# A change to a kernel

A Trainium2 kernel in raw Bass. Each change is traced through the code before it is run; then its result is given, and at the end why.

## The inputs

From the reference program:

~~~python
kernel_name = 'mk_vit_tower_cls_d2_tok_img512_r4_4c1adf'
~~~

The reference program's inputs, by name, type and shape:

~~~text
x: float32 [64, 3, 224, 224]
cls_tok: float32 [1, 1, 128]
L0_tok_W_main: float32 [64, 768]
L0_tok_b_main: float32 [64]
L0_tok_W_sx: float32 [16, 768]
L0_tok_b_sx: float32 [16]
L0_tok_W_sy: float32 [16, 768]
L0_tok_b_sy: float32 [16]
L0_tok_ln_g: float32 [128]
L0_tok_ln_b: float32 [128]
L0_attn_f_in_w: float32 [512, 128]
L0_attn_f_conv_w: float32 [256, 4]
L0_attn_f_conv_b: float32 [256]
L0_attn_f_xproj_w: float32 [40, 256]
L0_attn_f_dt_w: float32 [256, 8]
L0_attn_f_dt_b: float32 [256]
L0_attn_f_A_log: float32 [256, 16]
L0_attn_f_D: float32 [256]
L0_attn_f_out_w: float32 [128, 256]
L0_attn_b_in_w: float32 [512, 128]
L0_attn_b_conv_w: float32 [256, 4]
L0_attn_b_conv_b: float32 [256]
L0_attn_b_xproj_w: float32 [40, 256]
L0_attn_b_dt_w: float32 [256, 8]
L0_attn_b_dt_b: float32 [256]
L0_attn_b_A_log: float32 [256, 16]
L0_attn_b_D: float32 [256]
L0_attn_b_out_w: float32 [128, 256]
L0_attn_ln_f_g: float32 [128]
L0_attn_ln_f_b: float32 [128]
L0_attn_ln_b_g: float32 [128]
L0_attn_ln_b_b: float32 [128]
L0_attn_ln_ff_g: float32 [128]
L0_attn_ln_ff_b: float32 [128]
L0_attn_ffn_w1: float32 [512, 128]
L0_attn_ffn_b1: float32 [512]
L0_attn_ffn_w2: float32 [128, 512]
L0_attn_ffn_b2: float32 [128]
L0_ffn_router_w: float32 [11, 128]
L0_ffn_W1: float32 [6, 128, 341]
L0_ffn_b1: float32 [6, 341]
L0_ffn_W2: float32 [6, 341, 128]
L0_ffn_b2: float32 [6, 128]
L1_attn_weights_real: float32 [128, 128, 64]
L1_attn_weights_imag: float32 [128, 128, 64]
L1_ffn_Wa: float32 [3, 160, 160]
L1_ffn_ba: float32 [3, 160]
L1_ffn_Ws: float32 [3, 160, 160]
L1_ffn_bs: float32 [3, 160]
~~~

## The kernel

This version passes the check below. Parts that the changes do not touch are left out, as marked.

~~~python
from collections import namedtuple
from contextlib import ExitStack
import concourse.bass as bass
from concourse import mybir
import numpy as np
F32 = mybir.dt.float32
BF16 = mybir.dt.bfloat16
F32R = mybir.dt.float32r
ALU = mybir.AluOpType
ACT = mybir.ActivationFunctionType
AXX = mybir.AxisListType.X
P = 128
# ... lines 13 to 19 left out
PADL = L + 3
XP = PAIR * PADL
CH = 6
NS = 16
TAPS = 4
R = 8
# ... lines 26 to 28 left out
NPART = 11
MODES = 64
MB = 4
RING = 4
# ... lines 33 to 42 left out
class Signal:
    def __init__(self, ctx, nc, name, per=1, unit=1):
        self.sem = ctx.enter_context(nc.semaphore(name))
# ... lines 46 to 48 left out
    def at(self, n, j=None):
        return (n * self.per + 2 * self.per + (self.per if j is None else j)) * self.unit
class Shared:
    pass
def signals(ctx, nc, prefix, **per):
    made = [Signal(ctx, nc, f"{prefix}_{k}", v) for k, v in per.items()]
    return namedtuple("Signals", list(per))(*made)
def col(S, name, i=0):
    a = COLS[name][0] + i
    return S.cols[:, a:a + 1]
def in_stages(eng, G, lead, step):
    for n in range(-lead, 0):
        step(n, n // 2, n % 2, lambda k: n + k >= 0)
    whole = (G - lead) // 2
    with eng.Fori(0, whole) as i:
        for p in range(2):
            step(2 * i + p, i, p, lambda k: True)
    for n in range(2 * whole, G):
        step(n, n // 2, n % 2, lambda k: n + k < G)
def setup(nc, S, I):
    with ExitStack() as ctx:
# ... lines 70 to 76 stand in the diff
        w2 = ctx.enter_context(nc.sbuf_tensor("su_w2", [P, FF * D], F32))
        in_w = ctx.enter_context(nc.sbuf_tensor("su_in_w", [P, 2, 2 * D], F32))
        taps = ctx.enter_context(nc.sbuf_tensor("su_taps", [P, 2, TAPS, 2 * D], F32))
        sel = ctx.enter_context(nc.sbuf_tensor("su_sel", [96, 2 * NS], F32))
        ps = ctx.enter_context(nc.psum_tensor("su_ps", [P, 8, 512], F32))
        block = ctx.enter_context(nc.Block())
        loads = [(S.center[:], I.center), (S.mean[:], I.mean), (S.ident[:], I.ident), (sel[:], I.sel),
                 (S.cols[:], I.cols), (out_w[:], I.out_w), (w2[:], I.ffn_w2), (in_w[:], I.in_w_x), (taps[:], I.taps),
                 (S.zw[:], I.in_w_z), (S.xpw[:], I.xproj), (S.dtw[96:96 + R], I.dt_w), (S.w1[:], I.ffn_w1)]
        @block.sync
        def _(sp):
            for dst, src in loads:
                sp.dma_start(dst, src).then_inc(loaded, 16)
        @block.tensor
        def _(pe):
            pe.wait_ge(loaded, 16 * len(loads))
            for d in range(2):
                for half in range(2):
                    nc.tensor.matmul(ps[:, 0, (2 * d + half) * D:(2 * d + half + 1) * D],
                                     out_w[:, d, half * D:(half + 1) * D], S.center[:], start=True, stop=True)
# ... lines 97 to 103 left out
        def _(act):
            act.wait_ge(loaded, 16 * len(loads))
            nc.scalar.activation(S.sel[:], sel[:], ACT.Copy)
# ... lines 107 to 118 left out
        def _(dve):
# ... lines 120 to 131 left out
            parts = S.xpw[:, :, :, 0:96].rearrange("p d h (part bc s) -> p (d h) part bc s", part=3, bc=2)
# ... lines 133 to 149 left out
def tokens(nc, S, I):
    G = S.G
    M = NPATCH - GRID
    with ExitStack() as ctx:
# ... lines 154 to 157 left out
        sq, rec, nrm = (work[:, x * 2 * T:(x + 1) * 2 * T].rearrange("q (p t) -> q p t", p=2) for x in range(3))
# ... lines 159 to 163 left out
        wload = ctx.enter_context(nc.semaphore("tk_wload"))
        wfold_pe = ctx.enter_context(nc.semaphore("tk_wfold_pe"))
        wfold = ctx.enter_context(nc.semaphore("tk_wfold"))
        wlow = ctx.enter_context(nc.semaphore("tk_wlow"))
        cleared = ctx.enter_context(nc.semaphore("tk_cleared"))
        s = signals(ctx, nc, "tk", high=CH, low=CH, shifted=4 * CH, tok=CH, sq=1, var=1, log=1, rec=1, nrm=1, h=1,
                    cen=1, sq2=1, var2=1, log2=1, rec2=1, x=1)
# ... lines 171 to 189 left out
        def _(pe):
            for sig in (s.tok, s.var, s.cen, s.var2):
                sig.seed(pe)
# ... lines 193 to 202 left out
            def chunk(n, p, c):
                acc = tok_ps[:, p, 0:TP]
                if c == 0:
                    pe.wait_ge(s.nrm.sem, s.nrm.at(n - 2))
# ... lines 207 to 214 left out
            def step(n, i, p, live):
                for c in range(CH):
# ... lines 217 to 223 left out
                    if live(1) and c == 4:
                        pe.wait_ge(s.h.sem, s.h.at(n + 1))
                        pe.wait_ge(s.x.sem, s.x.at(n - 1))
                        nc.tensor.matmul(cen_ps[:, 1 - p, 0:T], S.center[:], S.h[:, bass.ds((n + 1) * T, T)],
                                         start=True, stop=True).then_inc(s.cen.sem, 1)
# ... lines 229 to 234 left out
        def _(act):
            for sig in (s.high, s.sq, s.log, s.rec, s.sq2, s.log2, s.rec2):
                sig.seed(act)
# ... lines 238 to 244 left out
            def step(n, i, p, live):
# ... lines 246 to 250 left out
                if live(0):
                    act.wait_ge(s.nrm.sem, s.nrm.at(n))
                    inverse_root(n, p, T, s.var2, s.log2, s.rec2)
                for c in range(CH):
                    if live(3):
# ... lines 256 to 259 left out
                        nc.scalar.activation(ph[:, c], pix[:, 1 - p, c], ACT.Copy).then_inc(s.high.sem, 1)
# ... lines 261 to 263 left out
                    if live(1) and c == 4:
                        act.wait_ge(s.cen.sem, s.cen.at(n + 1))
# ... lines 266 to 269 left out
        def _(pool):
            s.low.seed(pool)
            def step(n, i, p, live):
                if live(3):
                    for c in range(CH):
# ... lines 275 to 277 left out
                        nc.gpsimd.tensor_tensor(pl[:, c], pix[:, 1 - p, c], ph[:, c], ALU.subtract)\
# ... lines 279 to 281 left out
        def _(dve):
            for sig in (s.shifted, s.nrm, s.h, s.x):
                sig.seed(dve)
# ... lines 285 to 287 left out
            for k in range(3 * CH):
# ... lines 289 to 291 left out
                nc.vector.tensor_tensor(wl[:, k], bank_of(k), wh[:, k], ALU.subtract).then_inc(wlow, 1)
# ... lines 293 to 302 left out
            def normalize(n, p):
                dve.wait_ge(s.rec.sem, s.rec.at(n))
                nc.vector.scalar_tensor_tensor(out=nrm[:, p, 0:TP], in0=tok_ps[:, p, 0:TP], scalar=S.tok_bias_c[:],
                                               in1=rec[:, p, 0:TP], op0=ALU.add, op1=ALU.mult)\
                    .then_inc(s.nrm.sem, 1)
                dve.wait_ge(s.nrm.sem, s.nrm.at(n))
                nc.vector.tensor_scalar(images(S.h[:, bass.ds(n * T, T)])[:, :, 1:L], images(nrm[:, p, 0:TP]),
                                        col(S, "tok_g"), col(S, "tok_b"), ALU.mult, ALU.add).then_inc(s.h.sem, 1)
            def step(n, i, p, live):
                for c in range(CH):
                    if live(3):
                        shift(n + 3, c)
                    if live(0) and c == 0:
                        dve.wait_ge(s.rec2.sem, s.rec2.at(n))
                        nc.vector.tensor_tensor(images(S.X[:, bass.ds(n * XP, XP)])[:, :, 3:PADL],
                                                images(cen_ps[:, p, 0:T]), images(rec[:, p]), ALU.mult)\
                            .then_inc(s.x.sem, 1)
                    if live(1) and c == 1:
                        normalize(n + 1, 1 - p)
            in_stages(dve, G, LEAD, step)
def mamba(nc, S, I):
    G = S.G
    with ExitStack() as ctx:
        def sb(name, shape, dt=F32):
            return ctx.enter_context(nc.sbuf_tensor(f"mb_{name}", shape, dt))
        xflip = sb("xflip", [P, XP])
        xc = sb("xc", [P, 2, 2, T])
# ... lines 330 to 336 stand in the diff
        dt = sb("dt", [P, 2, 2, T])
        dtx = sb("dtx", [P, 2, 2, T])
        bs = sb("bs", [P, RING, T])
        db = sb("db", [P, 2, 2, T])
        da = sb("da", [P, RING, 2, T])
        hst = sb("hst", [P, 2, 2, T])
        hc = sb("hc", [P, 2, 2, T])
        yd = sb("yd", [P, 2, T])
        cg = sb("cg", [P, 2, T])
        sq = sb("sq", [P, T])
        h2 = sb("h2", [P, T])
        gl3 = sb("gl3", [P, T])
        ps = ctx.enter_context(nc.psum_tensor("mb_ps", [P, 8, 512], F32))
        b_ps, c_ps, y_ps, proj_ps, post_ps = ps[:, 0:2], ps[:, 2:4], ps[:, 4:6], ps[:, 6], ps[:, 7]
# ... lines 351 to 357 stand in the diff
        cen, cgd, sqd, var, log, rec, nrm = (
            [Signal(ctx, nc, f"mb_{x}{w}") for w in ("f", "b", "ff", "x")]
            for x in ("cen", "cg", "sq", "var", "log", "rec", "nrm"))
        block = ctx.enter_context(nc.Block())
        def images(ap):
            return ap.rearrange("q (b t) -> q b t", b=PAIR)
        gl = [rest[:, 0], rest[:, 1], images(xflip[:])[:, :, 3:PADL], gl3[:]]
        def x_of(n):
            return images(S.X[:, bass.ds(n * XP, XP)])
        def h_of(n):
            return S.h[:, bass.ds(n * T, T)]
        def before(which, n, last):
            if which == LN_X:
                return (LN_FF, n) if last else (LN_F, n + 1)
            return {LN_F: (LN_FF, n - 1), LN_B: (LN_X, n - 1), LN_FF: (LN_B, n)}[which]
        def following(n, d):
            return (n, 1) if d == 0 else (n + 1, 0)
        def preceding(n, d):
            return (n - 1, 1) if d == 0 else (n, 0)
        def later(n, d, k, steps, ahead):
# ... lines 378 to 381 left out
        def _(pe):
            for sig in (s.conv, s.z, s.xp, s.dtp, s.bb, s.cb, s.ys, s.up, *cen, *var):
                sig.seed(pe)
            def conv(n, d, half, taps):
                xin = x_of(n) if d == 0 else images(xflip[:])
                bank = post_ps if half else proj_ps
                if 0 in taps:
                    if half:
                        w = LN_X if d else LN_FF
                        pe.wait_ge(log[w].sem, log[w].at(n - 2))
                    elif d:
                        pe.wait_ge(s.dx.sem, s.dx.at(n, 2))
                        pe.wait_ge(s.flip.sem, s.flip.at(n))
                    else:
                        pe.wait_ge(s.gl.sem, s.gl.at(n - 2))
# ... lines 397 to 401 left out
            def gate(n, d, half, ahead):
                if half:
                    pe.wait_ge(s.zr.sem, s.zr.at(n, 2 * d + 1))
                elif ahead:
                    a, e = following(n, d)
                    pe.wait_ge(s.xb.sem, s.xb.at(a, 2 * e + 1))
                else:
                    pe.wait_ge(s.gl.sem, s.gl.at(n - 1))
                nc.tensor.matmul(proj_ps[:, 0:T], S.zw[:, d, half * D:(half + 1) * D], x_of(n)[:, :, 3:PADL],
                                 start=True, stop=True).then_inc(s.z.sem, 1)
            def project(n, d, k, gated=None):
                if k < 4:
                    conv(n, d, k // 2, [2 * (k % 2), 2 * (k % 2) + 1])
                elif k == 6:
                    if gated:
                        pe.wait_ge(s.zr.sem, s.zr.at(gated[0], 2 * gated[1] + 2))
                    pe.wait_ge(s.xc.sem, s.xc.at(n, d + 1))
                    for half in range(2):
                        mm = nc.tensor.matmul(proj_ps[0:96 + R, 0:T], S.xpw[:, d, half, :], xc[:, d, half],
                                              start=(half == 0), stop=(half == 1))
                    mm.then_inc(s.xp.sem, 1)
                elif k in (8, 9):
                    half = k - 8
                    if half == 0:
                        pe.wait_ge(s.dtr.sem, s.dtr.at(n, d + 1))
                        pe.wait_ge(s.res1.sem, s.res1.at(n, d + 1))
                    else:
                        pe.wait_ge(s.dx.sem, s.dx.at(n, 2 * d + 1))
                    nc.tensor.matmul(proj_ps[:, 0:T], S.dtw[96:96 + R, d, half * D:(half + 1) * D], dtr,
# ... lines 431 to 437 stand in the diff
            def spread_c(n, d, k):
                pe.wait_ge(s.hc.sem, s.hc.at(n, NS * d + k - 1))
                nc.tensor.matmul(c_ps[:, k % 2, 0:T], S.sel[:, NS + k:NS + k + 1].to_broadcast([96, D]), bc[:, d], start=True, stop=True)\
                    .then_inc(s.cb.sem, 1)
            def add(n, d, k):
                if k == 0:
                    pe.wait_ge(s.yd.sem, s.yd.at(n, 2 * d))
                pe.wait_ge(s.hc.sem, s.hc.at(n, NS * d + k + 1))
                for half in range(2):
                    mm = nc.tensor.matmul(y_ps[:, half, 0:T], S.ident[:], hc[:, k % 2, half], start=(k == 0),
                                          stop=(k == NS - 1))
                mm.then_inc(s.ys.sem, 1)
            def variance(which, n):
                pe.wait_ge(sqd[which].sem, sqd[which].at(n))
                nc.tensor.matmul(post_ps[:, 0:T], S.mean[:], sq[:], start=True, stop=True).then_inc(var[which].sem, 1)
            def free_bank(which, n, last=False):
                w, m = before(which, n, last)
# ... lines 455 to 462 stand in the diff
                for half in range(2):
                    nc.tensor.matmul(post_ps[:, 0:T], S.woc[:, (2 * d + half) * D:(2 * d + half + 1) * D], zs[:, d, half],
                                     start=(half == 0), stop=False)
                nc.tensor.matmul(post_ps[:, 0:T], S.ident[:], x_of(n)[:, :, 3:PADL], start=False, stop=True)\
                    .then_inc(cen[LN_F + d].sem, 1)
            def up(n, k, last):
                if k == 0:
                    free_bank(LN_FF, n)
                    pe.wait_ge(s.h2.sem, s.h2.at(n))
                elif k > 1:
                    pe.wait_ge(s.gl.sem, s.gl.at(n, k - 1))
                elif last:
                    pe.wait_ge(s.zr.sem, s.zr.at(n, 4))
                else:
                    pe.wait_ge(s.dx.sem, s.dx.at(n + 1, 4))
                bank = proj_ps if k % 2 else post_ps
                nc.tensor.matmul(bank[:, 0:T], S.w1[:, k * D:(k + 1) * D], h2[:], start=True, stop=True)\
                    .then_inc(s.up.sem, 1)
            def down(n, chunks):
                if 0 in chunks:
                    pe.wait_ge(s.gl.sem, s.gl.at(n, FF - 1))
                    nc.tensor.matmul(post_ps[:, 0:T], S.center[:], h2[:], start=True, stop=False)
                for k in chunks:
                    pe.wait_ge(s.gl.sem, s.gl.at(n, k + 1))
                    mm = nc.tensor.matmul(post_ps[:, 0:T], S.w2c[:, k * D:(k + 1) * D], gl[k], start=False,
                                          stop=(k == FF - 1))
                if FF - 1 in chunks:
                    mm.then_inc(cen[LN_FF].sem, 1)
            def center(n, last=False):
                free_bank(LN_X, n, last)
                pe.wait_ge(s.hn.sem, s.hn.at(n))
                nc.tensor.matmul(post_ps[:, 0:T], S.center[:], h_of(n), start=True, stop=True).then_inc(cen[LN_X].sem, 1)
            def forward_norm(n, k, ahead):
                if k == 6:
                    out_project(n, 0, ahead)
                elif k == 8:
                    variance(LN_F, n)
            def feed_forward(n, k, last=False):
                if k == 6:
                    out_project(n, 1, ahead=not last)
                elif k == 8:
                    variance(LN_B, n)
                elif k == 12:
                    for j in range(FF):
                        up(n, j, last)
                elif k == 13:
                    down(n, [0, 1])
                elif k == 14:
                    down(n, [2, 3])
                elif k == 15 and last:
                    variance(LN_FF, n)
            def expert_norm(n, k, last=False):
                if k == 0 and not last:
                    variance(LN_FF, n)
                elif k == 9:
                    center(n, last)
                elif k == 11:
                    variance(LN_X, n)
            def unit(n, d, first=False, ahead=True, late=True):
                for k in range(NS):
                    if k == 0 and not first:
                        add(*preceding(n, d), NS - 1)
# ... lines 525 to 534 left out
                    elif d == 1:
                        if late:
                            expert_norm(n - 1, k)
                        forward_norm(n, k, ahead)
                    if k > 0:
                        add(n, d, k - 1)
            for k in range(NS):
                project(0, 0, k)
            spread_b(0, 0, 0)
            spread_b(0, 0, 1)
            spread_b(0, 0, 2)
            spread_c(0, 0, 0)
            unit(0, 0, first=True)
            unit(0, 1, late=False)
            with pe.Fori(1, G - 1) as n:
                unit(n, 0)
                unit(n, 1)
            unit(G - 1, 0)
            unit(G - 1, 1, ahead=False)
            add(G - 1, 1, NS - 1)
            for k in range(NS):
                feed_forward(G - 1, k, last=True)
            for k in range(NS):
# ... lines 558 to 564 stand in the diff
                act.wait_ge(s.conv.sem, s.conv.at(n - 1))
                act.wait_ge(cen[LN_FF].sem, cen[LN_FF].at(n - 2))
                nc.scalar.activation(images(xflip[:])[:, :, PADL - 1:2:-1], x_of(n)[:, :, 3:PADL], ACT.Copy)\
                    .then_inc(s.flip.sem, 1)
            def silu_parts(n, d, half, kind):
                i = 2 * d + half + 1
                bank = post_ps if half and kind == "conv" else proj_ps
                if kind == "conv":
                    act.wait_ge(s.conv.sem, s.conv.at(n, i))
                    act.wait_ge(s.poly.sem, s.poly.at(n, 5 * d))
                    nc.scalar.activation(v[:, half], bank[:, 0:T], ACT.Tanh, bias=S.conv_b_half[:, d, half:half + 1],
                                         scale=0.5).then_inc(s.th.sem, 1)
                    act.wait_ge(s.yd.sem, s.yd.at(n - 1, 2 * d + 2))
                    act.wait_ge(s.dtx.sem, s.dtx.at(n - 1, d + 1))
                    nc.scalar.activation(xc[:, d, half], bank[:, 0:T], ACT.Identity, bias=col(S, f"conv_b{d}", half))\
                        .then_inc(s.xb.sem, 1)
                else:
                    act.wait_ge(s.z.sem, s.z.at(n, i))
                    act.wait_ge(s.dt.sem, s.dt.at(n, d + 1))
                    nc.scalar.activation(mag[:, half], bank[:, 0:T], ACT.Tanh, scale=0.5).then_inc(s.zt.sem, 1)
                    act.wait_ge(cen[LN_F + d].sem, cen[LN_F + d].at(n - 1))
                    nc.scalar.activation(zs[:, d, half], bank[:, 0:T], ACT.Copy).then_inc(s.zr.sem, 1)
            def project(n, d, k, gated=None):
                if k in (2, 4):
                    silu_parts(n, d, k // 2 - 1, "conv")
                elif k == 7:
                    act.wait_ge(s.xp.sem, s.xp.at(n, d + 1))
                    act.wait_ge(s.dtp.sem, s.dtp.at(n, 2 * d))
                    act.wait_ge(cen[LN_FF].sem, cen[LN_FF].at(n - 2))
# ... lines 594 to 608 stand in the diff
                    if gated:
                        act.wait_ge(s.zs.sem, s.zs.at(gated[0], gated[1] + 1))
                    nc.scalar.activation(mag[:], dt[:, d], ACT.Abs).then_inc(s.mag.sem, 1)
                    act.wait_ge(s.mag.sem, s.mag.at(n, d + 1))
                    act.wait_ge(s.db.sem, s.db.at(n - 1, NS * (d + 1)))
                    nc.scalar.activation(dtx[:, d], mag[:], ACT.Exp, scale=-1.0).then_inc(s.u.sem, 1)
                    act.wait_ge(s.u.sem, s.u.at(n, d + 1))
                    nc.scalar.activation(mag[:], dtx[:, d], ACT.Ln, bias=S.past_edge[:], scale=1.0 / (1.0 + EDGE))\
                        .then_inc(s.logw.sem, 1)
            def dt_in(n, d, half):
                act.wait_ge(s.dtp.sem, s.dtp.at(n, 2 * d + half + 1))
                act.wait_ge(s.da.sem, s.da.at(n - 1, 2 * NS * (d + 1)))
                nc.scalar.activation(dt[:, d, half], proj_ps[:, 0:T], ACT.Identity, bias=col(S, f"dt_b{d}", half))\
                    .then_inc(s.dx.sem, 1)
            def copy_b(n, d, k):
                j = NS * d + k + 1
                act.wait_ge(s.bb.sem, s.bb.at(n, j))
                act.wait_ge(s.db.sem, s.db.at(n, j - RING))
                nc.scalar.activation(bs[:, k % RING], b_ps[:, k % 2, 0:T], ACT.Copy).then_inc(s.bs.sem, 1)
            def decay(n, d, k):
# ... lines 629 to 631 left out
                for half in range(2):
                    nc.scalar.activation(images(da[:, k % RING, half])[:, :, 1:L], images(dt[:, d, half])[:, :, 1:L],
                                         ACT.Exp, scale=S.neg_a[:, d, half, k:k + 1]).then_inc(s.da.sem, 1)
            def squares(which, n, last=False):
                act.wait_ge(cen[which].sem, cen[which].at(n))
                w, m = before(which, n, last)
                act.wait_ge(nrm[w].sem, nrm[w].at(m))
                if which == LN_F:
                    act.wait_ge(s.hn.sem, s.hn.at(n - 1))
                elif which == LN_B:
                    act.wait_ge(nrm[LN_X].sem, nrm[LN_X].at(n - 1))
# ... lines 643 to 645 left out
                if which in (LN_F, LN_B):
                    nc.scalar.activation(g, post_ps[:, 0:T], ACT.Copy,
                                         scale=S.g_half[:, which:which + 1]).then_inc(cgd[which].sem, 1)
                elif which == LN_FF:
                    nc.scalar.activation(g, post_ps[:, 0:T], ACT.Identity, bias=S.ffn_b2_cg[:],
                                         scale=col(S, "ff_g")).then_inc(cgd[which].sem, 1)
                else:
                    nc.scalar.activation(g, post_ps[:, 0:T], ACT.Copy).then_inc(cgd[which].sem, 1)
                if which == LN_FF:
                    nc.scalar.activation(sq[:], post_ps[:, 0:T], ACT.Square, bias=S.ffn_b2_c[:])\
                        .then_inc(sqd[which].sem, 1)
                else:
                    nc.scalar.activation(sq[:], post_ps[:, 0:T], ACT.Square).then_inc(sqd[which].sem, 1)
            def inverse_root(which, n):
                act.wait_ge(var[which].sem, var[which].at(n))
                nc.scalar.activation(sq[:], post_ps[:, 0:T], ACT.Ln, bias=S.eps[:]).then_inc(log[which].sem, 1)
                act.wait_ge(log[which].sem, log[which].at(n))
                nc.scalar.activation(sq[:], sq[:], ACT.Exp, scale=-0.5).then_inc(rec[which].sem, 1)
            def forward_norm(n, k):
                if k == 7:
                    squares(LN_F, n)
                elif k == 9:
                    inverse_root(LN_F, n)
            def feed_forward(n, k, last=False):
                if k == 7:
                    squares(LN_B, n)
                elif k == 9:
                    inverse_root(LN_B, n)
# ... lines 674 to 680 stand in the diff
                        bank = proj_ps if j % 2 else post_ps
                        act.wait_ge(s.up.sem, s.up.at(n, j + 1))
                        src = images(bank[:, 0:T]) if j == 2 else bank[:, 0:T]
                        nc.scalar.activation(gl[j], src, ACT.Gelu_apprx_tanh, bias=col(S, "ffn_b1", j))\
                            .then_inc(s.gl.sem, 1)
                    act.preload_act_table_set(LOG_EXP)
                elif k == 15:
                    squares(LN_FF, n)
                    if last:
                        inverse_root(LN_FF, n)
            def expert_norm(n, k, last=False):
                if k == 1 and not last:
                    inverse_root(LN_FF, n)
                elif k == 10:
                    squares(LN_X, n, last)
                elif k == 12:
                    inverse_root(LN_X, n)
            def unit(n, d, first=False, ahead=True, late=True):
                for k in range(NS):
                    for state in later(n, d, k, 2, ahead):
# ... lines 701 to 711 left out
                    elif d == 1:
# ... lines 713 to 715 left out
                    if d == 1 and ahead and k == 13:
                        flip(n + 1)
                    if k >= NS - 2 and ahead:
                        decay(*following(n, d), k + 2 - NS)
            act.wait_ge(cleared, 2)
            flip(0)
            for k in range(NS):
                if k == 6:
                    act.preload_act_table_set(LOG_EXP)
                project(0, 0, k)
            for k in range(2):
                copy_b(0, 0, k)
                decay(0, 0, k)
            unit(0, 0, first=True)
            unit(0, 1, late=False)
            with act.Fori(1, G - 1) as n:
                unit(n, 0)
                unit(n, 1)
            unit(G - 1, 0)
            unit(G - 1, 1, ahead=False)
            for k in range(NS):
                feed_forward(G - 1, k, last=True)
            for k in range(NS):
# ... lines 739 to 752 stand in the diff
            def drive(n, d, k):
                j = NS * d + k + 1
                if k == 0:
                    pool.wait_ge(s.dtx.sem, s.dtx.at(n, d + 1))
                pool.wait_ge(s.bs.sem, s.bs.at(n, j))
                pool.wait_ge(s.st.sem, s.st.at(n, j - 2))
                nc.gpsimd.tensor_tensor(db[:, k % 2], dtx[:, d], bs[:, k % RING].unsqueeze(1).to_broadcast([P, 2, T]),
                                        ALU.mult).then_inc(s.db.sem, 1)
            def gate(n, d):
                pool.wait_ge(s.yd.sem, s.yd.at(n, 2 * d + 2))
                pool.wait_ge(s.zs.sem, s.zs.at(n, d + 1))
                nc.gpsimd.tensor_tensor(zs[:, d], yd[:], zs[:, d], ALU.mult).then_inc(s.yz.sem, 1)
            def norm(which, n):
                g = cg[:, which % 2]
                pool.wait_ge(rec[which].sem, rec[which].at(n))
                if which == LN_X:
                    nc.gpsimd.tensor_tensor(x_of(n)[:, :, 3:PADL], images(g), images(sq[:]), ALU.mult)\
                        .then_inc(nrm[which].sem, 1)
                else:
                    nc.gpsimd.tensor_tensor(g, g, sq[:], ALU.mult).then_inc(nrm[which].sem, 1)
            def unit(n, d, first=False, ahead=True, late=True):
                for k in range(NS):
# ... lines 775 to 778 left out
                    if k == 2 and d == 1 and late:
                        norm(LN_FF, n - 1)
                    if k == 2 and not first:
                        gate(*preceding(n, d))
# ... lines 783 to 793 left out
                unit(n, 1)
            unit(G - 1, 0)
            unit(G - 1, 1, ahead=False)
            gate(G - 1, 1)
            for which in (LN_B, LN_FF, LN_X):
                norm(which, G - 1)
        @block.vector
        def _(dve):
            for sig in (s.bc1, s.res1, s.relu, s.poly, s.dt, s.xc, s.zs, s.st, s.hc, s.yd, s.h2, s.hn, s.sums):
                sig.seed(dve)
            def project(n, d, k):
                step = lambda i: s.poly.at(n, 5 * d + i)
                if k == 5:
                    dve.wait_ge(s.xb.sem, s.xb.at(n, 2 * d + 2))
                    dve.wait_ge(s.th.sem, s.th.at(n, 2 * d + 2))
                    nc.vector.scalar_tensor_tensor(out=xc[:, d], in0=v[:], scalar=1.0, in1=xc[:, d], op0=ALU.add,
                                                   op1=ALU.mult).then_inc(s.xc.sem, 1)
                elif k == 7:
                    dve.wait_ge(s.xp.sem, s.xp.at(n, d + 1))
                    dve.wait_ge(s.cb.sem, s.cb.at(n - 1, NS * (d + 1)))
# ... lines 814 to 821 stand in the diff
                    dve.wait_ge(s.u.sem, s.u.at(n, d + 1))
                    nc.vector.tensor_scalar(v[:], dtx[:, d], EDGE, None, ALU.min).then_inc(s.poly.sem, 1)
                    dve.wait_ge(s.poly.sem, step(1))
                    dve.wait_ge(s.logw.sem, s.logw.at(n, d + 1))
                    nc.vector.scalar_tensor_tensor(out=dtx[:, d], in0=v[:], scalar=-4.0 / 3.0, in1=v[:],
                                                   op0=ALU.add, op1=ALU.mult).then_inc(s.poly.sem, 1)
                    dve.wait_ge(s.mag.sem, s.mag.at(n, d + 1))
                    nc.vector.tensor_scalar(dt[:, d], dt[:, d], 0.0, None, ALU.max).then_inc(s.relu.sem, 1)
                elif k == 12:
                    dve.wait_ge(s.poly.sem, step(2))
                    nc.vector.scalar_tensor_tensor(out=dtx[:, d], in0=dtx[:, d], scalar=2.0, in1=v[:],
                                                   op0=ALU.add, op1=ALU.mult).then_inc(s.poly.sem, 1)
                    dve.wait_ge(s.poly.sem, step(3))
                    nc.vector.scalar_tensor_tensor(out=dtx[:, d], in0=dtx[:, d], scalar=-4.0, in1=v[:],
                                                   op0=ALU.add, op1=ALU.mult).then_inc(s.poly.sem, 1)
                elif k == 13:
                    dve.wait_ge(s.relu.sem, s.relu.at(n, d + 1))
                    nc.vector.scalar_tensor_tensor(out=mag[:], in0=mag[:], scalar=0.0, in1=dt[:, d],
                                                   op0=ALU.max, op1=ALU.add).then_inc(s.poly.sem, 1)
                    dve.wait_ge(s.poly.sem, step(5))
                    nc.vector.scalar_tensor_tensor(out=dt[:, d], in0=dtx[:, d], scalar=-0.25, in1=mag[:],
                                                   op0=ALU.mult, op1=ALU.add).then_inc(s.dt.sem, 1)
            def scan(n, d, k):
                j = NS * d + k + 1
                dve.wait_ge(s.db.sem, s.db.at(n, j))
                dve.wait_ge(s.hc.sem, s.hc.at(n, j - 2))
                dve.wait_ge(s.da.sem, s.da.at(n, 2 * j))
                nc.vector.tensor_tensor_scan(hst[:, k % 2].rearrange("q h t -> q (h t)"),
                                             da[:, k % RING].rearrange("q h t -> q (h t)"),
                                             db[:, k % 2].rearrange("q h t -> q (h t)"), 0.0, ALU.mult, ALU.add)\
# ... lines 852 to 859 left out
            def skip(n, d):
                dve.wait_ge(s.ys.sem, s.ys.at(n, NS * (d + 1)))
                dve.wait_ge(s.yz.sem, s.yz.at(n, d))
# ... lines 863 to 868 left out
            def half_sum(n):
                dve.wait_ge(nrm[LN_F].sem, nrm[LN_F].at(n))
                dve.wait_ge(nrm[LN_B].sem, nrm[LN_B].at(n))
                dve.wait_ge(cen[LN_FF].sem, cen[LN_FF].at(n - 1))
                nc.vector.scalar_tensor_tensor(out=h2[:], in0=cg[:, 0], scalar=S.b_half[:], in1=cg[:, 1],
                                               op0=ALU.add, op1=ALU.add).then_inc(s.h2.sem, 1)
            def residual(n):
                dve.wait_ge(nrm[LN_FF].sem, nrm[LN_FF].at(n))
                nc.vector.scalar_tensor_tensor(out=h_of(n), in0=cg[:, LN_FF % 2], scalar=col(S, "ff_b"), in1=h_of(n),
                                               op0=ALU.add, op1=ALU.add).then_inc(s.hn.sem, 1)
            def token_sums(n):
                dve.wait_ge(nrm[LN_X].sem, nrm[LN_X].at(n))
                nc.vector.tensor_reduce(S.sums[:, bass.ds(n * PAIR, PAIR)], x_of(n)[:, :, 3:PADL], AXX, ALU.add)\
                    .then_inc(s.sums.sem, 1)
            def unit(n, d, first=False, ahead=True, late=True):
                for k in range(NS):
                    scan(n, d, k)
                    if k == 1 and not first:
                        skip(*preceding(n, d))
# ... lines 888 to 891 left out
                    elif not first:
                        read_out(*preceding(n, d), NS - 1)
                    if k != 7 and ahead:
                        project(*following(n, d), k)
                    if k == 6:
                        dve.wait_ge(s.zr.sem, s.zr.at(n, 2 * d + 2))
                        dve.wait_ge(s.zt.sem, s.zt.at(n, 2 * d + 2))
                        nc.vector.scalar_tensor_tensor(out=zs[:, d], in0=mag[:], scalar=1.0, in1=zs[:, d], op0=ALU.add,
# ... lines 900 to 906 left out
            nc.vector.memset(da[:], 0.0).then_inc(cleared, 1)
# ... lines 908 to 922 left out
def route(nc, S, I):
    B = S.B
    with ExitStack() as ctx:
# ... lines 926 to 928 left out
        lg, pr, eq, rest, one, two, sel = (sb(x, [B, NPART]) for x in ("lg", "pr", "eq", "rest", "one", "two", "sel"))
# ... lines 930 to 932 left out
        loaded = ctx.enter_context(nc.semaphore("rt_loaded"))
        logits = ctx.enter_context(nc.semaphore("rt_logits"))
        shifted = ctx.enter_context(nc.semaphore("rt_shifted"))
        expd = ctx.enter_context(nc.semaphore("rt_exp"))
        chosen = ctx.enter_context(nc.semaphore("rt_chosen"))
        turned = ctx.enter_context(nc.semaphore("rt_turned"))
        copied = ctx.enter_context(nc.semaphore("rt_copied"))
        spread = ctx.enter_context(nc.semaphore("rt_spread"))
        step = ctx.enter_context(nc.semaphore("rt_dve_step"))
# ... lines 942 to 964 left out
        def _(dve):
# ... lines 966 to 974 left out
            v.tensor_scalar(lg[:], eq[:], sc[:, 0:1], None, ALU.subtract).then_inc(shifted, 1)
# ... lines 976 to 978 left out
            then(v.tensor_scalar(rest[:], pr[:], sc[:, 2:3], None, ALU.mult))
            for hot, c in ((one, 3), (two, 4)):
                then(v.tensor_reduce(sc[:, c:c + 1], rest[:], AXX, ALU.max))
                then(v.scalar_tensor_tensor(out=eq[:], in0=rest[:], scalar=sc[:, c:c + 1], in1=keys[:],
# ... lines 983 to 985 left out
                if hot is one:
                    then(v.scalar_tensor_tensor(out=rest[:], in0=one[:], scalar=-2.0, in1=rest[:],
# ... lines 988 to 1004 left out
def experts(nc, S, I):
    G = S.G
    N = EXP * EC
    HELD = 6
    LEAD = 4
    with ExitStack() as ctx:
# ... lines 1011 to 1015 left out
        gh, gl = sb("gh", [P, HELD, T]), sb("gl", [P, HELD, T])
        up_ps = ctx.enter_context(nc.psum_tensor("ex_up_ps", [P, HELD, 512], F32))
        out_ps = ctx.enter_context(nc.psum_tensor("ex_out_ps", [P, 2, 512], F32))
        w_high = ctx.enter_context(nc.semaphore("ex_w_high"))
        w_low = ctx.enter_context(nc.semaphore("ex_w_low"))
# ... lines 1021 to 1036 left out
        def _(pe):
            for sig in (s.up, s.down):
                sig.seed(pe)
# ... lines 1040 to 1051 left out
            def down(n, c):
# ... lines 1053 to 1058 left out
                three(out_ps[:, e % 2, 0:T], w2h[:, w], w2l[:, w], gh[:, c % HELD], gl[:, c % HELD], part == 0,
                      part == EC - 1).then_inc(s.down.sem, 1)
            def group(n, p, first=False):
                for c in range(N):
# ... lines 1063 to 1065 left out
                    elif not first:
# ... lines 1067 to 1077 left out
        def _(act):
            s.gelu.seed(act)
            s.xh.seed(act)
            def split_x(n, p):
                act.wait_ge(s.up.sem, s.up.at(n - 2))
                xn = S.X[:, bass.ds(n * XP, XP)].rearrange("q (b t) -> q b t", b=PAIR)[:, :, 3:PADL]
                nc.scalar.activation(xh[:, p].rearrange("q (b t) -> q b t", b=PAIR), xn, ACT.Copy).then_inc(s.xh.sem, 1)
# ... lines 1085 to 1092 left out
            nc.scalar.activation(w1h[:], S.mw1[:], ACT.Copy).then_inc(w_high, 1)
            split_x(0, 0)
            nc.scalar.activation(w2h[:], S.mw2[:], ACT.Copy).then_inc(w_high, 1)
            in_pairs(act, group)
        @block.gpsimd
        def _(pool):
            for sig in (s.xl, s.low01):
                sig.seed(pool)
            def split_x(n, p):
# ... lines 1102 to 1105 left out
                nc.gpsimd.tensor_tensor(halves(xl[:, p]), xn, halves(xh[:, p]), ALU.subtract).then_inc(s.xl.sem, 1)
            def group(n, p, ahead):
                for c in range(N):
                    if c % EC < 2:
                        pool.wait_ge(s.high.sem, s.high.at(n, c + 1))
                        pool.wait_ge(s.down.sem, s.down.at(n, c + 1 - HELD))
                        nc.gpsimd.tensor_tensor(gl[:, c % HELD], g[:, c % HELD], gh[:, c % HELD], ALU.subtract)\
                            .then_inc(s.low01.sem, 1)
                    elif c == N // 2 + 2 and ahead:
# ... lines 1115 to 1118 left out
        def _(dve):
            for sig in (s.added, s.biased, s.high, s.low2):
                sig.seed(dve)
# ... lines 1122 to 1136 left out
            def group(n, p, ahead, first=False):
                for c in range(N):
# ... lines 1139 to 1141 left out
                    if c % EC == 2:
                        dve.wait_ge(s.high.sem, s.high.at(n, c + 1))
                        nc.vector.tensor_tensor(gl[:, c % HELD], g[:, c % HELD], gh[:, c % HELD], ALU.subtract)\
                            .then_inc(s.low2.sem, 1)
                    k = c - LEAD - 1
                    if k % EC == EC - 1:
                        if k >= 0:
                            add(n, k // EC)
                        elif not first:
                            add(n - 1, EXP + k // EC)
            for w, (raw, high, low) in enumerate(((S.mw1, w1h, w1l), (S.mw2, w2h, w2l))):
                dve.wait_ge(w_high, w + 1)
                nc.vector.tensor_tensor(low[:], raw[:], high[:], ALU.subtract).then_inc(w_low, 1)
# ... lines 1155 to 1161 left out
def spectrum(nc, S, I):
    G, B = S.G, S.B
    L2 = L - P
    with ExitStack() as ctx:
# ... lines 1166 to 1172 left out
        loaded = ctx.enter_context(nc.semaphore("sp_loaded"))
        s = signals(ctx, nc, "sp", cen=1, sq=1, var=1, log=1, rec=1, y=1, turn=2, yt=2, freq=2, q=2)
# ... lines 1175 to 1181 left out
        def _(pe):
            for sig in (s.cen, s.var, s.turn, s.freq):
                sig.seed(pe)
            pe.wait_ge(loaded, 32)
            def center(n, p):
                pe.wait_ge(s.y.sem, s.y.at(n - 2))
                nc.tensor.matmul(cen_ps[:, p, 0:T], S.center[:], S.h[:, bass.ds(n * T, T)], start=True, stop=True)\
                    .then_inc(s.cen.sem, 1)
# ... lines 1190 to 1224 left out
        def _(act):
            for sig in (s.sq, s.log, s.rec, s.q):
                sig.seed(act)
            act.preload_act_table_set(LOG_EXP)
            def squares(n, p):
                act.wait_ge(s.cen.sem, s.cen.at(n))
# ... lines 1231 to 1238 left out
            def store(n):
                for b in range(PAIR):
                    act.wait_ge(s.freq.sem, s.freq.at(n, b + 1))
                    nc.scalar.activation(Qv[:, :, :, bass.ds(n * PAIR + b, 1)],
                                         f_ps[:, b, 0:3 * MODES].rearrange("q (c m o) -> q c m o", c=3, o=1), ACT.Copy)\
# ... lines 1244 to 1257 left out
        def _(dve):
            for sig in (s.y, s.yt):
                sig.seed(dve)
# ... lines 1261 to 1271 left out
def mix(nc, S, I):
    B = S.B
# ... lines 1274 to 1315 left out
def finish(nc, S, I, out):
    G = S.G
    with ExitStack() as ctx:
# ... lines 1319 to 1323 left out
        sq, rec, nrm, res = (sb(x, [P, 2, T]) for x in ("sq", "rec", "nrm", "res"))
        t_ps, i_ps, cen_ps, var_ps = (ctx.enter_context(nc.psum_tensor(f"fi_{x}", [P, 2, 512], F32))
                                      for x in ("t_ps", "i_ps", "cen_ps", "var_ps"))
        loaded = ctx.enter_context(nc.semaphore("fi_loaded"))
        s = signals(ctx, nc, "fi", of=1, turn=1, ot=1, inv=1, hv=1, cen=1, sq=1, var=1, log=1, rec=1, nrm=1, res=1)
# ... lines 1329 to 1346 left out
        def _(pe):
            for sig in (s.turn, s.inv, s.cen, s.var):
                sig.seed(pe)
            def step(n, i, p, live):
# ... lines 1351 to 1361 left out
                if live(1):
                    pe.wait_ge(s.hv.sem, s.hv.at(n + 1))
                    pe.wait_ge(s.nrm.sem, s.nrm.at(n - 1))
                    nc.tensor.matmul(cen_ps[:, 1 - p, 0:T], S.center[:], h_of(n + 1), start=True, stop=True)\
                        .then_inc(s.cen.sem, 1)
# ... lines 1367 to 1375 left out
        def _(act):
            for sig in (s.ot, s.sq, s.log, s.rec):
                sig.seed(act)
            def step(n, i, p, live):
                if live(0):
                    act.wait_ge(s.var.sem, s.var.at(n))
                    act.wait_ge(s.nrm.sem, s.nrm.at(n - 2))
# ... lines 1383 to 1385 left out
                if live(1):
                    act.wait_ge(s.cen.sem, s.cen.at(n + 1))
                    act.wait_ge(s.var.sem, s.var.at(n - 1))
                    nc.scalar.activation(sq[:, 1 - p], cen_ps[:, 1 - p, 0:T], ACT.Square).then_inc(s.sq.sem, 1)
                if live(3):
                    act.wait_ge(s.turn.sem, s.turn.at(n + 3))
                    act.wait_ge(s.inv.sem, s.inv.at(n + 2))
                    nc.scalar.activation(ot[:], t_ps[:, 1 - p, 0:PAIR * D].rearrange("q (b e) -> q b e", b=PAIR),
                                         ACT.Copy).then_inc(s.ot.sem, 1)
# ... lines 1395 to 1397 left out
        def _(pool):
            for sig in (s.of, s.res):
                sig.seed(pool)
            def step(n, i, p, live):
# ... lines 1402 to 1405 left out
                if live(0):
                    pool.wait_ge(s.nrm.sem, s.nrm.at(n))
                    pool.wait_ge(stored[p].sem, stored[p].at(i - 1))
                    nc.gpsimd.tensor_tensor(res[:, p], nrm[:, p], h_of(n), ALU.add).then_inc(s.res.sem, 1)
            in_stages(pool, G, LEAD, step)
        @block.vector
        def _(dve):
            for sig in (s.hv, s.nrm):
                sig.seed(dve)
            def step(n, i, p, live):
                if live(0):
                    dve.wait_ge(s.rec.sem, s.rec.at(n))
                    dve.wait_ge(s.res.sem, s.res.at(n - 2))
                    nc.vector.tensor_tensor(nrm[:, p], cen_ps[:, p, 0:T], rec[:, p], ALU.mult).then_inc(s.nrm.sem, 1)
# ... lines 1420 to 1423 left out
def vit_tower(nc, I, out):
    G = I.pixels.shape[0]
    B = G * PAIR
    with ExitStack() as ctx:
        def sb(name, shape, dt=F32):
            return ctx.enter_context(nc.sbuf_tensor(name, shape, dt))
        S = Shared()
        S.G, S.B = G, B
        S.center, S.mean, S.ident = sb("center", [P, D]), sb("mean", [P, D]), sb("ident", [P, D])
        S.cols, S.eps, S.past_edge = sb("cols", [P, NCOLS]), sb("eps", [P, 1]), sb("past_edge", [P, 1])
        S.h = sb("h", [P, B * L])
        S.sums = sb("sums", [P, B])
        S.tok_bias_c, S.ffn_b2_c, S.ffn_b2_cg = sb("tok_bias_c", [P, 1]), sb("ffn_b2_c", [P, 1]), sb("ffn_b2_cg", [P, 1])
        S.g_half, S.b_half = sb("g_half", [P, 2]), sb("b_half", [P, 1])
        S.conv_b_half, S.skip_half = sb("conv_b_half", [P, 2, 2]), sb("skip_half", [P, 2, 2])
        with ExitStack() as held:
            S.X = held.enter_context(nc.sbuf_tensor("X", [P, B * PADL], F32))
            with ExitStack() as weights:
# ... lines 1442 to 1446 left out
                S.xpw, S.dtw = wt("xpw", [P, 2, 2, 96 + R]), wt("dtw", [P, 2, 2 * D])
# ... lines 1448 to 1458 left out
        S.O = sb("O", [P, B * 2 * MODES])
# ... lines 1460 to 1464 left out
def laid_out(x):
    f = lambda a: np.ascontiguousarray(np.asarray(a))
    B = x["x"].shape[0]
# ... lines 1468 to 1475 left out
    at = lambda a: a.transpose(0, 1, 2, 4, 3, 5)
# ... lines 1477 to 1508 left out
    both = lambda g: np.stack([g(x, k) for k in "fb"], axis=1)
# ... lines 1510 to 1514 left out
    def xproj(x, k):
        v = x[f"L0_attn_{k}_xproj_w"]
        v = np.concatenate([v[R:]] * 3 + [v[:R]], axis=0)
        return v.T.reshape(2, D, 96 + R).transpose(1, 0, 2)
# ... lines 1519 to 1549 left out
    I = namedtuple("Inputs", [k[3:] for k in arrays])(*given)
# ... lines 1551 to 1555 left out
~~~

## The check

Each version is built for the chip and then run in the instruction-level simulator with its race detector on. The run must end, and the outputs must be finite and agree with the reference within bounds. A version can fail by a data race, a semaphore race, a deadlock, NaN or inf, wrong values, a read of memory that it has not written, or a refusal by the build. The simulator fills memory that was never written with NaN and refuses most reads of bytes that still belong to an earlier tile.

## Change 1, to the kernel above

~~~diff
--- before.py
+++ after.py
@@ -70,7 +70,6 @@
         loaded = ctx.enter_context(nc.semaphore("su_loaded"))
         cleared = ctx.enter_context(nc.semaphore("su_cleared"))
         folded_pe = ctx.enter_context(nc.semaphore("su_folded_pe"))
-        folded = ctx.enter_context(nc.semaphore("su_folded"))
         a_exp = ctx.enter_context(nc.semaphore("su_a_exp"))
         dve_step = ctx.enter_context(nc.semaphore("su_dve_step"))
         out_w = ctx.enter_context(nc.sbuf_tensor("su_out_w", [P, 2, 2 * D], F32))
@@ -330,7 +329,7 @@
         zs = sb("zs", [P, 2, 2, T])
         bc = sb("bc", [96, 2, T], BF16)
         rest = sb("rest", [P, 2, T])
-        res1, res2, dtr = rest[0:96, 0], rest[0:96, 1], rest[96:96 + R, 0]
+        res1, dtr = rest[0:96, 0], rest[96:96 + R, 0]
         part2 = sb("part2", [96, T], BF16)
         mag = sb("mag", [P, 2, T])
         v = sb("v", [P, 2, T])
@@ -351,7 +350,7 @@
         cleared = ctx.enter_context(nc.semaphore("mb_cleared"))
         s = signals(
             ctx, nc, "mb", flip=1, conv=4, th=4, xb=4, xc=2, z=4, zt=4, zr=4, zs=2, xp=2, bc1=2, res1=2, part2=2,
-            res2=2, bc=4, dtr=2, dtp=4, dx=4, relu=2, mag=2, u=2, logw=2, poly=10, dt=2, dtx=2,
+            second=2, third=2, dtr=2, dtp=4, dx=4, relu=2, mag=2, u=2, logw=2, poly=10, dt=2, dtx=2,
             bb=2 * NS, bs=2 * NS, db=2 * NS, da=4 * NS, st=2 * NS, cb=2 * NS, hc=2 * NS, ys=2 * NS,
             yd=4, yz=2, h2=1, up=4, gl=4, hn=1, sums=1)
         LN_F, LN_B, LN_FF, LN_X = range(4)
@@ -431,7 +430,8 @@
                                      start=True, stop=True).then_inc(s.dtp.sem, 1)
             def spread_b(n, d, k):
                 if k == 0:
-                    pe.wait_ge(s.bc.sem, s.bc.at(n, 2 * d + 2))
+                    pe.wait_ge(s.second.sem, s.second.at(n, d + 1))
+                    pe.wait_ge(s.third.sem, s.third.at(n, d + 1))
                 pe.wait_ge(s.bs.sem, s.bs.at(n, NS * d + k - 1))
                 nc.tensor.matmul(b_ps[:, k % 2, 0:T], S.sel[:, k:k + 1].to_broadcast([96, D]), bc[:, d], start=True, stop=True)\
                     .then_inc(s.bb.sem, 1)
@@ -455,8 +455,7 @@
                 pe.wait_ge(log[w].sem, log[w].at(m))
             def out_project(n, d, ahead):
                 if ahead:
-                    a, e = (n + 1, 0) if d == 0 else (n + 1, 1)
-                    pe.wait_ge(s.xb.sem, s.xb.at(a, 2 * e + 2))
+                    pe.wait_ge(s.xb.sem, s.xb.at(n + 1, 2 * d + 2))
                 else:
                     free_bank(LN_F + d, n)
                 pe.wait_ge(s.yz.sem, s.yz.at(n, d + 1))
@@ -558,7 +557,7 @@
                 expert_norm(G - 1, k, last=True)
         @block.scalar
         def _(act):
-            for sig in (s.th, s.xb, s.zt, s.zr, s.part2, s.bc, s.dtr, s.dx, s.mag, s.u, s.logw, s.bs, s.da, s.gl, s.flip,
+            for sig in (s.th, s.xb, s.zt, s.zr, s.part2, s.second, s.dtr, s.dx, s.mag, s.u, s.logw, s.bs, s.da, s.gl, s.flip,
                         *cgd, *sqd, *log, *rec):
                 sig.seed(act)
             def flip(n):
@@ -594,15 +593,10 @@
                     nc.scalar.activation(dtr, proj_ps[96:96 + R, 0:T], ACT.Copy).then_inc(s.dtr.sem, 1)
                 elif k == 8:
                     act.wait_ge(s.res1.sem, s.res1.at(n, d + 1))
-                    act.wait_ge(s.res2.sem, s.res2.at(n, d))
-                    act.wait_ge(s.bc.sem, s.bc.at(n, 2 * d))
-                    nc.scalar.activation(part2[:], res1, ACT.Copy).then_inc(s.part2.sem, 1)
-                    act.wait_ge(s.part2.sem, s.part2.at(n, d + 1))
-                    nc.scalar.activation(bc[32:64, d], part2[32:64], ACT.Copy).then_inc(s.bc.sem, 1)
+                    act.wait_ge(s.third.sem, s.third.at(n, d))
+                    nc.scalar.activation(part2[64:96], res1[64:96], ACT.Copy).then_inc(s.part2.sem, 1)
+                    nc.scalar.activation(bc[32:64, d], res1[32:64], ACT.Copy).then_inc(s.second.sem, 1)
                     dt_in(n, d, 0)
-                elif k == 9:
-                    act.wait_ge(s.res2.sem, s.res2.at(n, d + 1))
-                    nc.scalar.activation(bc[64:96, d], res2[64:96], ACT.Copy).then_inc(s.bc.sem, 1)
                 elif k == 10:
                     dt_in(n, d, 1)
                     act.wait_ge(s.dx.sem, s.dx.at(n, 2 * d + 2))
@@ -674,7 +668,8 @@
                 elif k == 12:
                     act.wait_ge(cen[LN_FF].sem, cen[LN_FF].at(n - 1))
                     if not last:
-                        act.wait_ge(s.res2.sem, s.res2.at(n + 1, 2))
+                        act.wait_ge(s.second.sem, s.second.at(n + 1, 2))
+                        act.wait_ge(s.third.sem, s.third.at(n + 1, 2))
                         act.wait_ge(s.dtp.sem, s.dtp.at(n + 1, 4))
                         act.wait_ge(s.conv.sem, s.conv.at(n + 1, 4))
                     for j in range(FF):
@@ -739,14 +734,16 @@
                 expert_norm(G - 1, k, last=True)
         @block.gpsimd
         def _(pool):
-            for sig in (s.res2, s.dtx, s.db, s.yz, *nrm):
+            for sig in (s.third, s.dtx, s.db, s.yz, *nrm):
                 sig.seed(pool)
             def project(n, d, k):
                 if k == 8:
                     pool.wait_ge(s.part2.sem, s.part2.at(n, d + 1))
-                    pool.wait_ge(s.bc.sem, s.bc.at(n, 2 * d))
-                    pool.wait_ge(cen[LN_FF].sem, cen[LN_FF].at(n - 2))
-                    nc.gpsimd.tensor_tensor(res2, res1, part2[:], ALU.subtract).then_inc(s.res2.sem, 1)
+                    a, e = preceding(n, d)
+                    pool.wait_ge(s.db.sem, s.db.at(a, NS * e + 10))
+                    nc.gpsimd.tensor_tensor(bc[64:96, d], res1[64:96], part2[64:96], ALU.subtract)\
+                        .then_inc(s.third.sem, 1)
+                    pool.wait_ge(s.third.sem, s.third.at(n, d + 1))
                 elif k == 14:
                     pool.wait_ge(s.dt.sem, s.dt.at(n, d + 1))
                     nc.gpsimd.tensor_tensor(dtx[:, d], dt[:, d], xc[:, d], ALU.mult).then_inc(s.dtx.sem, 1)
@@ -814,8 +811,8 @@
                     dve.wait_ge(s.bb.sem, s.bb.at(n - 1, NS * (d + 1)))
                     nc.vector.tensor_copy(bc[:, d], proj_ps[0:96, 0:T]).then_inc(s.bc1.sem, 1)
                     dve.wait_ge(s.bc1.sem, s.bc1.at(n, d + 1))
-                    dve.wait_ge(s.part2.sem, s.part2.at(n, d))
-                    dve.wait_ge(s.res2.sem, s.res2.at(n, d))
+                    dve.wait_ge(s.second.sem, s.second.at(n, d))
+                    dve.wait_ge(s.third.sem, s.third.at(n, d))
                     dve.wait_ge(cen[LN_FF].sem, cen[LN_FF].at(n - 2))
                     nc.vector.tensor_tensor(res1, proj_ps[0:96, 0:T], bc[:, d], ALU.subtract).then_inc(s.res1.sem, 1)
                 elif k == 11:
~~~

### Trace

1. Hunks in order.
   - Setup drops the semaphore `folded`.
   - `mamba` drops the view `res2` (`rest[0:96, 1]`).
   - The signals `res2=2, bc=4` become `second=2, third=2`.
   - PE `spread_b` waits for `second` and `third` instead of `bc`.
   - PE `out_project` gets a rewritten `xb` index.
   - The seed lists of ScalarE and GpSimd swap names.
   - ScalarE `project` at k=8 writes `part2[64:96]` and `bc[32:64, d]`; its k=9 arm is gone.
   - ScalarE `feed_forward` at k=12 waits for `second` and `third` instead of `res2`.
   - GpSimd `project` at k=8 writes `bc[64:96, d]` directly, with a new wait on `db` and one on `third`.
   - DVE `project` at k=7 waits for `second` and `third` instead of `part2` and `res2`.

2. `folded`. The printed setup lines do not use it. Lines 97-103, 107-118, 120-131 and 133-149 are left out, so its absence there cannot be read. No printed line breaks.

3. `out_project`. Old, d=0: `at(n+1, 2)`; old, d=1: `at(n+1, 4)`. New: `2*d+2` gives 2 and 4. Identical.

4. Arithmetic of the three-part split. Old: rows 0-31 hold bf16(x), rows 32-63 hold bf16(res1), rows 64-95 hold bf16(res1 - part2). In the new code DVE `tensor_copy(bc[:, d], ...)` still fills all 96 rows and `res1` is the fp32 remainder. ScalarE writes `bc[32:64, d]` from `res1[32:64]`, which rounds once to bf16, where the old code copied an already rounded value exactly: equal. GpSimd subtracts `part2[64:96]` from `res1[64:96]` and rounds on the write, where the old code stored fp32 and then rounded; the remainder is the same. `xproj` repeats its rows three times, so each 32-row group holds its own copy of B and C. Values are unchanged.

5. Unwritten bytes. `part2[0:64]` is now never written. The only reader printed is GpSimd on `part2[64:96]`. `rest[:, 1]` loses its `res2` writer, and is still written by the gelu as `gl[1]` before `down` reads it. No NaN source.

6. Legality. The GpSimd operands are all SBUF, 32 partitions starting at 64; bf16 out, fp32 and bf16 in. No PSUM is named. ScalarE reads SBUF rows 64-95 and 32-63 and writes the same rows. The subtract is no accumulation.

7. Semaphore counts. `at(n, j) = 2n + 4 + j` for `second` and `third`. Each has one increment per (n, d). After (0,0) `second` is 5 if seeded to 4, which is `at(0,1)`; after (0,1) it is 6, `at(0,2)`; the middle trip n=3, d=0 asks 11, that is 4 plus 7 units. ScalarE seeds and increments only `second`, GpSimd only `third`. The body of `seed` is left out, but every signal uses it alike. No two engines raise one semaphore.

8. Does PE read `bc` too early? `spread_b` k=0 waits `second.at(n, d+1)` and `third.at(n, d+1)`. The increment of `second` follows ScalarE's wait on `res1`, which DVE raises after waiting for `bc1`, so rows 0-31 are in too. Rows 32-63 carry `second`, rows 64-95 carry `third`. `spread_c` and k>0 follow on PE after these waits. Closed.

9. Is `bc[:, d]` overwritten while PE reads unit (n-1, d)? DVE waits `cb.at(n-1, NS*(d+1))` and `bb` likewise before its copy. ScalarE's write follows through `res1`; GpSimd's follows through `part2`, raised after ScalarE's wait on `res1`. Both overwrites of DVE's rows are ordered by the same chain.

10. `res1` reuse. Readers at (n, d) are now two ScalarE copies and GpSimd. The next DVE write waits for `second` (the second copy) and `third`. The read by the `part2` copy is covered separately: GpSimd waits for `part2` before raising `third`. So dropping DVE's wait on `part2` loses nothing, without leaning on ScalarE's completion order.

11. `part2` reuse. ScalarE waits `third.at(n, d)`, the completion of the preceding unit's subtract, before writing `part2[64:96]`. The removed wait on its own `part2` guarded a read of `part2` by ScalarE that no longer exists.

12. `rest` as `gl`. The gelu at k=12 writes `gl[0]` and `gl[1]`, for feed-forward n while (n+1, 1) has been projected. It waits `second.at(n+1, 2)` and `third.at(n+1, 2)`, so all readers of `res1` have finished; `dtp` covers `dtr`. The next writer of `rest[:, 0]`, DVE at (n+2, 0), still waits `cen[LN_FF].at(n)`, after `down` has read it. GpSimd's removed `cen` wait protected its write to `res2`, which is gone. ScalarE keeps its own `cen` wait at k=7.

13. Is the new wait on `db` a self-deadlock? GpSimd waits `db.at(a, NS*e+10)`, and after the seed only GpSimd's `drive` raises `db`. For (0,0) the preceding unit is (-1, 1): -32 + 64 + 26 = 58, under the value 64 that `at(0, 0)` denotes. For (0,1): `at(0, 10)` = 74, which needs drives k=0..9 of (0,0) issued before this point. For (n,0) in the loop it is `at(n-1, 26)`, again drive k=9 of the current unit. If step k drives k+1 before projecting, the tenth drive is already ahead in the queue; if it drives k only, nine are issued and the engine stalls for ever. Lines 775-778 and 783-793 are left out, so the lead cannot be read. Drive k=9 itself needs `st` for k=7 and `bs` for k=9, and ScalarE's `later(n, d, k, 2, ahead)` runs two steps ahead; neither depends on this unit's `third` in printed lines. The two-slot `db` allows a lead of one. The verdict cannot take an unseen line as a fault.

14. Other cycles. Of `second` and `third`, DVE k=7 waits only on the preceding unit's. ScalarE k=8 waits on `res1` of this unit and the preceding `third`. GpSimd k=8 waits on `part2`, then on its own `third`, just issued. PE waits on both later. The chain DVE, ScalarE, GpSimd, PE has no backward edge. The removed k=9 arm took only a wait on `res2` and the write that `third` now replaces.

15. Weighing. The riskiest new access is GpSimd's direct write of `bc[64:96, d]`; it is closed by `pool.wait_ge(s.part2.sem, ...)` before it and by PE's `third` wait after it. What stays open is the issue position of the tenth drive, with deadlock as the way to fail, and a hidden use of `folded`. The forecast is that the version passes.

Verdict before the run: it passes the check (chance of passing: 85 in 100).

### Result

The version passed the check.

## Why change 1 passed

A near version failed with a data race:

~~~text
RaceCondition: Serialization hazard (Pool instruction with Q7 core 0 reading SBUF partitions 64-79 then Pool instruction with Q7 core 4 reading SBUF partitions 64-79): the earlier instruction is Pool instruction #207 and engine Pool is only synchronized with Pool instructions through #206 when the current instruction issues; two Q7 cores both reading, or both writing, the same 16 SBUF partitions at the same time can corrupt data and hang the Pool engine (seen on trn2 hardware). Make the Pool engine wait for the earlier instruction's completion before it issues the current one.
Earlier instruction:
[cut]
~~~

From that version to this one:

~~~diff
--- before.py
+++ after.py
@@ -71,5 +71,4 @@
         cleared = ctx.enter_context(nc.semaphore("su_cleared"))
         folded_pe = ctx.enter_context(nc.semaphore("su_folded_pe"))
-        folded = ctx.enter_context(nc.semaphore("su_folded"))
         a_exp = ctx.enter_context(nc.semaphore("su_a_exp"))
         dve_step = ctx.enter_context(nc.semaphore("su_dve_step"))
@@ -457,6 +456,5 @@
             def out_project(n, d, ahead):
                 if ahead:
-                    a, e = (n + 1, 0) if d == 0 else (n + 1, 1)
-                    pe.wait_ge(s.xb.sem, s.xb.at(a, 2 * e + 2))
+                    pe.wait_ge(s.xb.sem, s.xb.at(n + 1, 2 * d + 2))
                 else:
                     free_bank(LN_F + d, n)
@@ -742,6 +740,9 @@
                 if k == 8:
                     pool.wait_ge(s.part2.sem, s.part2.at(n, d + 1))
+                    a, e = preceding(n, d)
+                    pool.wait_ge(s.db.sem, s.db.at(a, NS * e + 10))
                     nc.gpsimd.tensor_tensor(bc[64:96, d], res1[64:96], part2[64:96], ALU.subtract)\
                         .then_inc(s.third.sem, 1)
+                    pool.wait_ge(s.third.sem, s.third.at(n, d + 1))
                 elif k == 14:
                     pool.wait_ge(s.dt.sem, s.dt.at(n, d + 1))
~~~

The change narrows Pool's subtract to `bc[64:96, d], res1[64:96], part2[64:96]`. Pool cores are counted from an operand's start partition, so core 0 handles partitions 64-79 and core 1 handles 80-95. In a full-width Pool instruction such as `drive`'s `tensor_tensor`, starting at 0, core 4 handles 64-79.

The deciding rule comes from the message: two Q7 cores must not both read, or both write, the same 16 partitions at once. The Trainium skill's GPSIMD Engine Reference adds that consecutive Pool instructions are no barrier between cores.

The near version lacked both Pool waits. Its message has core 0 reading 64-79 in #207, then core 4 reading them, with Pool synchronized only through #206. The earlier one is likely the subtract and the later one likely the full-width `dtx` multiply at k=14, the next Pool instruction after the startup subtract; the cut message names neither. `pool.wait_ge(s.third.sem, s.third.at(n, d + 1))` after the subtract closes that direction.

The opposite order is closed by `pool.wait_ge(s.db.sem, s.db.at(a, NS * e + 10))`, which waits for drive k=9 of the unit in progress. Omitting only this wait was not run. The pass also shows that this wait can be met. It is a simulator result and settles nothing about the chip.

The trace in hindsight. The forecast was right, but its reasons miss the main risk. Step 6 checks the 32-partition operands for legality and never asks which cores serve them.

Step 15 is false where it says the riskiest access "is closed by `pool.wait_ge(s.part2.sem, ...)` before it and by PE's `third` wait after it". Those order it against ScalarE and PE; against neighbouring Pool instructions it is closed by Pool's own `db` and `third` waits.

Step 13 recounts correctly: 58, 74, and j=26 for drive k=9. It treats the wait only as a possible deadlock and rested on left-out lines; the pass shows that the tenth drive is issued in time. Step 2's doubt about a hidden use of `folded` is settled too. The near version kept `folded` and the old `out_project` index; neither bears on the hazard.

To carry over. When a Pool instruction moves to operands starting at a nonzero partition, work out which core serves each 16 partitions there and in the full-width Pool instructions on both sides, and check for a Pool wait on completion in each direction.
